# A change to a kernel

A Trainium2 kernel in raw Bass. Each change is traced through the code before it is run; then its result is given, and at the end why.

## The inputs

The reference program's inputs, by name, type and shape:

~~~text
x: float32 [100000, 128]
src: int32 [50000]
dst: int32 [50000]
edge_attr_16: float32 [50000, 16]
node_type_3: int32 [100000]
L0_gnn_Wv: float32 [128, 128]
L0_gnn_asv: float32 [128]
L0_gnn_adv: float32 [128]
L0_gnn_Wev: float32 [16, 128]
L0_gnn_aev: float32 [128]
L0_gnn_bv: float32 [128]
L0_gnn_Wr: float32 [128, 128]
L0_gnn_asr: float32 [128]
L0_gnn_adr: float32 [128]
L0_gnn_Wer: float32 [16, 128]
L0_gnn_aer: float32 [128]
L0_gnn_br: float32 [128]
L0_gnn_Wi: float32 [128, 128]
L0_gnn_asi: float32 [128]
L0_gnn_adi: float32 [128]
L0_gnn_Wei: float32 [16, 128]
L0_gnn_aei: float32 [128]
L0_gnn_bi: float32 [128]
~~~

## The kernel

This version passes the check below. Parts that the changes do not touch are left out, as marked.

~~~python
import concourse.bass as bass
from concourse import mybir
from contextlib import ExitStack
def gat_kernel(nc, x, src, dst, edge_attr, node_type, convs, out):
    fp32 = mybir.dt.float32
    i32 = mybir.dt.int32
    bf16 = mybir.dt.bfloat16
    ALU = mybir.AluOpType
    ACT = mybir.ActivationFunctionType
    X_AXIS = mybir.AxisListType.X
    N, C = x.shape
    E, ED = edge_attr.shape
    P = 128
    T = 3
    BIG = 1.0e30
    EPS = 1e-5
    TINY = 1e-16
    BJ = 8
    BLOCK = P * BJ
    FULL_BLOCKS = N // BLOCK
    TAIL_P = (N - FULL_BLOCKS * BLOCK) // BJ
    BLOCKS = FULL_BLOCKS + 1
    assert FULL_BLOCKS * BLOCK + TAIL_P * BJ == N
    SLOTS = 4
    BLOCK_LOOPS = FULL_BLOCKS // SLOTS
    U = 7
    LANE_EDGES = -(-E // (P * U * SLOTS)) * U * SLOTS
    GROUPS = LANE_EDGES // U
    FULL_LANES = E // LANE_EDGES
    LAST_LANE = E - FULL_LANES * LANE_EDGES
    assert FULL_LANES == P - 1 and 1 < LAST_LANE < LANE_EDGES
# ... lines 32 to 36 left out
    LATER = GROUPS - RING - DIRECT
# ... lines 38 to 40 left out
    ATTR_CHUNK = LANE_EDGES // 4
# ... lines 42 to 44 left out
    acc_rows = nc.dram_tensor("acc_rows", (P * LANE_EDGES, C), fp32).ap()
# ... lines 46 to 50 left out
    with ExitStack() as ctx:
# ... lines 52 to 55 left out
        def sem(name):
            return ctx.enter_context(nc.semaphore(name))
# ... lines 58 to 60 left out
        W3 = sb("W3", [P, T, C])
        WT = sb("WT", [P, T, C])
        We3 = sb("We3", [ED, T, C])
        WeT = sb("WeT", [P, T, ED])
        a_src = sb("a_src", [P, T])
        a_dst = sb("a_dst", [P, T])
        a_edge = sb("a_edge", [P, T])
        a_edge_bc = sb("a_edge_bc", [P, T, P])
        V_src = sb("V_src", [P, T])
        V_dst = sb("V_dst", [P, T])
        g_edge = sb("g_edge", [P, T, ED])
        bias_parts = sb("bias_parts", [T * REP, BJ * C], bf16)
        src_idx = sb("src_idx", [P, LANE_EDGES], i32)
        row_idx = sb("row_idx", [P, LANE_EDGES], i32)
        out_idx = sb("out_idx", [P, LANE_EDGES], i32)
        fix_idx = sb("fix_idx", [P, 1], i32)
        restart = sb("restart", [P, LANE_EDGES])
        head_end = sb("head_end", [P, LANE_EDGES])
        edge_score = sb("edge_score", [P, LANE_EDGES, T])
        M_all = sb("M_all", [P, LANE_EDGES + 1])
        S_all = sb("S_all", [P, LANE_EDGES + 1])
# ... lines 82 to 93 left out
        px = sb("px", [P, U, C])
# ... lines 95 to 101 left out
        rs = sb("rs", [P, BJ])
# ... lines 103 to 111 left out
        cols = sb("cols", [P, 6])
        cin = sb("cin", [P, 4])
        types = px[:, :, :].rearrange("p a c -> p (a c)")[:, 0:BLOCKS * BJ].bitcast(i32)\
            .rearrange("p (b j) -> p b j", j=BJ)
        dI = acc[:, 0, 0:4, :].rearrange("p a c -> p (a c)")[:, 0:LANE_EDGES].bitcast(i32)
        nI = acc[:, 1, 0:4, :].rearrange("p a c -> p (a c)")[:, 0:LANE_EDGES].bitcast(i32)
        pI = xst[:, 0, 0:4, :].rearrange("p a c -> p (a c)")[:, 0:LANE_EDGES].bitcast(i32)
        dF = xst[:, 1, 0:4, :].rearrange("p a c -> p (a c)")[:, 0:LANE_EDGES]
        nF = accT[:, 0, 0:LANE_EDGES]
        pF = accT[:, 1, 0:LANE_EDGES]
        hd = px[:, 0:4, :].rearrange("p a c -> p (a c)")[:, 0:LANE_EDGES]
        attr_c = acc[:, :, :, :].rearrange("p q u c -> p (q u c)")[:, 0:ATTR_CHUNK * ED]\
            .rearrange("p (j d) -> p j d", d=ED)
        attr_prod = accT[:, :, :].rearrange("p q n -> p (q n)")[:, 0:ATTR_CHUNK * ED]\
            .rearrange("p (j d) -> p j d", d=ED)
        ps_x = [pb("ps_x0"), pb("ps_x1")]
        ps_b = [pb("ps_b0"), pb("ps_b1")]
        ps_w = [pb("ps_w0"), pb("ps_w1")]
        banks = [*ps_w, *ps_b]
        ps_a = pb("ps_a")
        ps_o = pb("ps_o", 1024, bf16)
        s_const = sem("s_const")
        s_par = sem("s_par")
# ... lines 135 to 143 left out
        s_setT = sem("s_setT")
        s_setC = sem("s_setC")
# ... lines 146 to 172 left out
        e_rep = sem("e_rep")
        e_ohT_ps = sem("e_ohT_ps")
        e_ohT = sem("e_ohT")
        e_expo = sem("e_expo")
        e_exp = sem("e_exp")
        e_px = sem("e_px")
        e_acc = sem("e_acc")
        e_accT_ps = sem("e_accT_ps")
        e_accT = sem("e_accT")
        e_w = sem("e_w")
        e_w_used = sem("e_w_used")
        e_bsel = sem("e_bsel")
        e_bsel_used = sem("e_bsel_used")
        e_z = sem("e_z")
        e_var = sem("e_var")
        e_std = sem("e_std")
        e_norm_par = sem("e_norm_par")
        e_norm = sem("e_norm")
# ... lines 191 to 196 stand in the diff
        e_dve_a = sem("e_dve_a")
        e_dve_b = sem("e_dve_b")
        e_dve_c = sem("e_dve_c")
        e_dve_n = sem("e_dve_n")
        e_scan = sem("e_scan")
        s_dve_last = sem("s_dve_last")
        f_pe = sem("f_pe")
        f_dve = sem("f_dve")
        f_act = sem("f_act")
        f_rows = sem("f_rows")
        f_head = sem("f_head")
        f_out = sem("f_out")
        PAR_LOADS = 5 * T
        BIAS_LOADS = T
        block = ctx.enter_context(nc.Block())
        @block.sync
        def _(sp):
            def value(v):
# ... lines 215 to 231 left out
            flat = src[0:FULL_LANES * LANE_EDGES].rearrange("(p j) -> p j", j=LANE_EDGES)
            sp.dma_start(src_idx[0:112, :], flat[0:112, :]).then_inc(s_src, 16)
            sp.dma_start(src_idx[112:FULL_LANES, :], flat[112:FULL_LANES, :]).then_inc(s_src, 16)
            sp.dma_start(src_idx[FULL_LANES:P, 0:LAST_LANE],
                         src[FULL_LANES * LANE_EDGES:E].rearrange("(a j) -> a j", a=1)).then_inc(s_src, 16)
# ... lines 237 to 247 left out
            for t, (W, a_s, a_d, We, a_e, b) in enumerate(convs):
                sp.dma_start(W3[:, t, :], W).then_inc(s_par, 16)
                sp.dma_start(We3[:, t, :], We).then_inc(s_par, 16)
                for col, a in ((a_src, a_s), (a_dst, a_d), (a_edge, a_e)):
                    sp.dma_start(col[:, t:t + 1], a.rearrange("(c a) -> c a", a=1)).then_inc(s_par, 16)
            sp.wait_ge(s_pad, 7)
            first = FULL_LANES * LANE_EDGES
            for buf, shift in ((dI, 0), (nI, 1), (pI, -1)):
                body = dst[max(shift, 0):][0:FULL_LANES * LANE_EDGES].rearrange("(p j) -> p j", j=LANE_EDGES)
# ... lines 257 to 259 left out
                else:
                    sp.dma_start(buf[0:1, 1:LANE_EDGES],
                                 dst[0:LANE_EDGES - 1].rearrange("(a j) -> a j", a=1)).then_inc(s_dst, 16)
                    body = dst[LANE_EDGES - 1:first - 1].rearrange("(p j) -> p j", j=LANE_EDGES)
# ... lines 264 to 270 left out
            def node_step(b, i, k):
                known = isinstance(b, int)
                if (not known or b > 0) and (not known or b + 3 < BLOCKS):
                    load_block(b + 3, i + (1 if k > 0 else 0), (k + 3) % SLOTS, size(b + 3))
                if not known or b + 2 < BLOCKS:
                    store_rows(b + 2, (k + 2) % SLOTS, size(b + 2))
                if not known or b > 0:
                    store_out(b - 1, (k + 3) % SLOTS, size(b - 1))
            for b in range(2):
                store_rows(b, b, P)
            for b in range(SLOTS):
                node_step(b, 0, b)
            with sp.Fori(1, BLOCK_LOOPS - 1) as i:
                for k in range(SLOTS):
                    node_step(SLOTS * i + k, i, k)
            for b in range(SLOTS * (BLOCK_LOOPS - 1), BLOCKS + 1):
                node_step(b, b // SLOTS, b % SLOTS)
            kept = acc_rows.rearrange("(p j) c -> p j c", j=LANE_EDGES)
# ... lines 289 to 298 left out
            def announce(i, k):
                landed = value(16 * i)
                sp.wait_ge(s_refill[k], landed)
                sp.sem_inc(s_xs, 1)
# ... lines 303 to 306 left out
            with sp.Fori(2, LATER // SLOTS + 1) as i:
# ... lines 308 to 313 left out
            with sp.Fori(LATER // SLOTS + 1, GROUPS // SLOTS) as i:
                for k in range(SLOTS):
                    keep(SLOTS * i + k, k % 2)
            for q in range(2):
                sp.wait_ge(s_keep[q], 16 * (GROUPS // 2))
        @block.gpsimd
        def _(pool):
            pool.memset(src_idx[:, :], 0).then_inc(s_pad, 1)
            pool.memset(types[:, FULL_BLOCKS, :], 0).then_inc(s_pad, 1)
            pool.memset(ident[:, :], 0.0).then_inc(s_const, 1)
            pool.memset(own_j[:, :], 1.0).then_inc(s_const, 1)
            for v in (onehot3[:, :, :, :], bias_parts[:, :]):
                pool.memset(v, 0).then_inc(s_pad, 1)
            pool.wait_ge(s_const, 2)
            pool.affine_select(out=ident[:, :], in_=ident[:, :], compare_op=ALU.not_equal, fill=1.0,
                               base=0, pattern=[[-1, P]], channel_multiplier=1).then_inc(s_const, 1)
            pool.affine_select(out=own_j[:, :], in_=own_j[:, :], compare_op=ALU.is_ge, fill=0.0,
                               base=0, pattern=[[-T, BJ]], channel_multiplier=1).then_inc(s_const, 1)
            pool.wait_ge(s_const, 4)
            pool.affine_select(out=own_j[:, :], in_=own_j[:, :], compare_op=ALU.is_ge, fill=0.0,
                               base=T - 1, pattern=[[T, BJ]], channel_multiplier=-1).then_inc(s_const, 1)
            pool.memset(ones[:, :], 1.0).then_inc(s_const, 1)
            pool.iota(lane_base[:, :], [[0, 1]], base=-1, channel_multiplier=LANE_EDGES).then_inc(s_const, 1)
            for buf in (dI, nI, pI):
                pool.memset(buf, PAD_DST).then_inc(s_pad, 1)
            full = edge_attr[0:FULL_LANES * LANE_EDGES, :].rearrange("(p j) d -> p j d", j=LANE_EDGES)
            CHUNK_STEPS = T * (1 + ED.bit_length() - 1)
            def load_attr(c):
                lo, hi = c * ATTR_CHUNK, (c + 1) * ATTR_CHUNK
                if c == 0:
                    pool.wait_ge(s_idx, 1)
                    pool.wait_ge(s_setC, 2)
# ... lines 346 to 350 left out
                if n > 0:
                    e = FULL_LANES * LANE_EDGES + lo
                    pool.dma_start(attr_c[FULL_LANES:P, 0:n, :],
                                   edge_attr[e:e + n, :].rearrange("(a j) d -> a j d", a=1)).then_inc(s_attr, 16)
            def edge_scores(c):
# ... lines 356 to 359 left out
                for t in range(T):
                    pool.tensor_tensor(attr_prod, attr_c, g_edge[:, t, :].unsqueeze(1)
                                       .to_broadcast([P, ATTR_CHUNK, ED]), ALU.mult).then_inc(s_score, 1)
                    done += 1
                    pool.wait_ge(s_score, done)
                    half = ED // 2
                    while half:
                        into = attr_prod[:, :, 0:half] if half > 1 else edge_score[:, lo:hi, t:t + 1]
                        pool.tensor_tensor(into, attr_prod[:, :, 0:half], attr_prod[:, :, half:2 * half],
                                           ALU.add).then_inc(s_score, 1)
# ... lines 370 to 413 left out
            for g in range(RING):
# ... lines 415 to 417 left out
                if g >= 3:
                    src_landed(LATER + g - 3)
                    pool.sem_inc(s_xs, 1)
            for g in range(RING - 3, RING):
                src_landed(LATER + g)
                pool.sem_inc(s_xs, 1)
# ... lines 424 to 426 left out
            for g in range(GROUPS + LAG):
                if g < SLOTS:
                    pool.wait_ge(s_bsel_used, 2 * (BLOCKS - (BLOCKS - 1 - g) % SLOTS))
                if g < GROUPS:
# ... lines 431 to 435 left out
                if g == SLOTS:
                    for d in range(DIRECT):
                        src_landed(LATER + RING + d)
                        pool.sem_inc(s_xs, 1)
# ... lines 440 to 442 left out
                if g == GROUPS + LAG - 1:
                    pool.wait_ge(e_z, GROUPS)
                    gather(row_idx, 0, rows[:, 0, 0, :], node_rows, f_rows)
                    for q in range(2):
                        pool.wait_ge(s_keep[q], 16 * (GROUPS // 2))
# ... lines 448 to 450 left out
            for k in range(SLOTS):
                pool.wait_ge(s_sc[k], 16 * U * (GROUPS // SLOTS))
# ... lines 453 to 458 left out
        def _(pe):
            def transpose(o, i, n, eye=ident):
                return nc.tensor.transpose(o, i, eye[0:n, 0:n])
# ... lines 462 to 468 left out
                transpose(ps_o[0:T * REP, 0:p], onehot3[0:p, k % 2, :, :].rearrange("p r n -> p (r n)"), p,
                          ident_b).then_inc(s_ohT_ps, 1)
            def node_sums(b, i, k):
                p = size(b)
                pe.wait_ge(s_row_in[k], 16 * (i + 1))
                pe.wait_ge(s_ohT, b + 1)
                for h in range(2):
                    pe.wait_ge(s_bsel_used, back(2 * b, 3 - h))
                    bank = banks[2 * (k % 2) + h][0:p, :]
                    nc.tensor.matmul(bank, lhsT=onehotT[:, k % 2, 0:p],
                                     rhs=bias_parts[:, h * 4 * C:(h + 1) * 4 * C], start=True, stop=False)
                    nc.tensor.matmul(bank.rearrange("p (j c) -> p j c", c=C), lhsT=ident[0:p, 0:p],
                                     rhs=rows[0:p, k, 4 * h:4 * h + 4, 0:C], start=False, stop=True)\
                        .then_inc(s_bsel, 1)
            def node_step(b, i, k):
                node_sums(b, i, k)
                if not isinstance(b, int) or b + 1 < BLOCKS:
                    node_types(b + 1, (k + 1) % SLOTS)
# ... lines 487 to 508 stand in the diff
            def source_transposed(g, k):
                pe.wait_ge(s_staged, g + 1)
                for h, (lo, hi) in enumerate(((0, 4), (4, U))):
                    pe.wait_ge(e_accT, back(2 * g, 3 - h))
                    pe.wait_ge(e_xdT, back(2 * g, 1 - h))
                    for u in range(lo, hi):
                        last = transpose(ps_x[h][:, (u - lo) * P:(u - lo + 1) * P], xst[:, k % 2, u, :], P)
                    last.then_inc(e_xT_ps, 1)
            def source_scores(g, k):
                pe.wait_ge(e_xT, 2 * g + 2)
                pe.wait_ge(e_al_used, g)
# ... lines 520 to 525 stand in the diff
                node_step(b, b // SLOTS, b % SLOTS)
            pe.wait_ge(s_ohT, BLOCKS)
            pe.wait_ge(s_bsel_used, 2 * BLOCKS)
            def dst_transposed(g, i, k):
                pe.wait_ge(s_gr[k], 16 * U * (i + 1))
                for h, (lo, hi) in enumerate(((0, 4), (4, U))):
                    pe.wait_ge(e_xT, 2 * g + 1 + h)
                    for u in range(lo, hi):
                        last = transpose(ps_x[h][:, (u - lo) * P:(u - lo + 1) * P], rows[:, k, u, 0:C], P)
                    last.then_inc(e_xdT_ps, 1)
            def dst_scores(g):
                pe.wait_ge(e_xdT, 2 * g + 2)
                for u in range(U):
                    last = nc.tensor.matmul(ps_a[:, u * T:(u + 1) * T], lhsT=xdT[:, u * P:(u + 1) * P],
                                            rhs=V_dst[:, :], start=False, stop=u == U - 1)
                last.then_inc(e_al, 1)
            def types_transposed(g, k):
                pe.wait_ge(e_rep, g + 1)
                pe.wait_ge(e_ohT, g)
                transpose(ps_o[0:T * REP, 0:P], onehot3[:, k % 2, :, :].rearrange("p r n -> p (r n)"), P, ident_b)\
                    .then_inc(e_ohT_ps, 1)
            def sums_transposed(g, k):
                q = k % 2
                for h, (lo, hi) in enumerate(((0, 4), (4, U))):
                    pe.wait_ge(e_xdT, 2 * g + 3 + h if not isinstance(g, int) else min(2 * g + 3 + h, 2 * GROUPS))
                    pe.wait_ge(e_acc, U * g + hi)
                    for u in range(lo, hi):
                        last = transpose(ps_x[h][:, (u - lo) * P:(u - lo + 1) * P], acc[:, q, u, :], P)
                    last.then_inc(e_accT_ps, 1)
            def apply_w(g, k, tiles):
                q = k % 2
                for u in tiles:
# ... lines 558 to 564 left out
                    nc.tensor.matmul(banks[u % 4][:, 0:T * C], lhsT=accT[:, q, u * P:(u + 1) * P],
                                     rhs=W3[:, :, :].rearrange("p t c -> p (t c)"), start=True, stop=True)\
                        .then_inc(e_w, 1)
            def biases(g, k):
                pe.wait_ge(e_ohT, g + 1)
                pe.wait_ge(e_w_used, U * g)
                for h, (lo, hi) in enumerate(((0, 4), (4, U))):
                    nc.tensor.matmul(ps_b[h][:, 0:(hi - lo) * C], lhsT=onehotT[:, k % 2, :],
                                     rhs=bias_parts[:, lo * C:hi * C], start=True, stop=True).then_inc(e_bsel, 1)
            def edge_step(g, i, k):
                known = isinstance(g, int)
                if not known or g + 1 < GROUPS:
                    dst_scores(g + 1)
                if not known or g > 0:
                    apply_w(g - 1, (k + 3) % SLOTS, (4, 5, 6))
                if not known or g < GROUPS:
                    sums_transposed(g, k)
                    biases(g, k)
                    apply_w(g, k, (0, 1))
                    if not known or g + 2 < GROUPS:
                        source_transposed(g + 2, (k + 2) % SLOTS)
                    apply_w(g, k, (2, 3))
                    if not known or g + 1 < GROUPS:
                        types_transposed(g + 1, (k + 1) % SLOTS)
                    if not known or g + 2 < GROUPS:
                        dst_transposed(g + 2, i + (1 if k >= 2 else 0), (k + 2) % SLOTS)
                        source_scores(g + 2, (k + 2) % SLOTS)
# ... lines 592 to 597 left out
            for g in range(SLOTS):
                edge_step(g, 0, g)
            with pe.Fori(1, GROUPS // SLOTS - 1) as i:
                for k in range(SLOTS):
                    edge_step(SLOTS * i + k, i, k)
            for g in range(GROUPS - SLOTS, GROUPS + 1):
                edge_step(g, g // SLOTS, g % SLOTS)
            pe.wait_ge(f_dve, 1)
            for c in range(5):
                last = transpose(ps_x[c // 4][0:1, (c % 4) * P:(c % 4 + 1) * P], cols[:, c:c + 1], P)
            last.then_inc(f_pe, 1)
            pe.wait_ge(f_dve, 3)
            nc.tensor.matmul(ps_b[0][:, :], lhsT=ones[0:1, :], rhs=xT[0:1, 1, 0:4 * P], start=True, stop=True)
            nc.tensor.matmul(ps_b[1][:, 0:1], lhsT=xT[0:1, 1, 4 * P:5 * P], rhs=ones[0:1, 0:1],
                             start=True, stop=True).then_inc(f_pe, 1)
            transpose(ps_w[0][:, 0:P], acc[:, (GROUPS - 1) % 2, U - 1, :], P)
# ... lines 614 to 619 left out
            pe.wait_ge(f_dve, 4)
            nc.tensor.matmul(ps_w[1][:, 0:T * C], lhsT=accT[:, 0, 0:P], rhs=W3[:, :, :].rearrange("p t c -> p (t c)"),
                             start=True, stop=True).then_inc(f_pe, 1)
            pe.wait_ge(f_act, 3)
            nc.tensor.matmul(ps_a[:, 0:C], lhsT=onehotT[:, 0, :], rhs=bias_parts[:, 0:C],
                             start=True, stop=True).then_inc(f_pe, 1)
        @block.scalar
        def _(act):
            def copy(o, i):
                return nc.scalar.activation(o, i, ACT.Copy)
            def normalise(zz, q, first, n, p, done):
                for j in range(n):
                    last = nc.scalar.activation(zz[0:p, j, :], zz[0:p, j, :], ACT.Identity,
                                                bias=nbias[0:p, q, first + j:first + j + 1],
                                                scale=rstd[0:p, q, first + j:first + j + 1])
                last.then_inc(done, 1)
# ... lines 636 to 660 left out
            def node_step(b, i, k):
                known = isinstance(b, int)
                if not known or b > 0:
                    deviations(b - 1, (k + 3) % SLOTS)
                if not known or b + 1 < BLOCKS:
                    types_out(b + 1, (k + 1) % SLOTS)
                if not known or b + 2 < BLOCKS:
                    rows_types(b + 2, i + (1 if k >= 2 else 0), (k + 2) % SLOTS)
                    types_copied(b + 2, (k + 2) % SLOTS)
                if not known or b > 0:
                    layer_norm(b - 1, (k + 3) % SLOTS)
# ... lines 672 to 676 left out
            for b in range(SLOTS):
                node_step(b, 0, b)
            with act.Fori(1, BLOCK_LOOPS) as i:
                for k in range(SLOTS):
                    node_step(SLOTS * i + k, i, k)
# ... lines 682 to 687 left out
            def source_out(g, k):
                act.wait_ge(e_al, back(g, 1))
                for h, (lo, hi) in enumerate(((0, 4), (4, U))):
                    act.wait_ge(e_xT_ps, 2 * g + h + 1)
                    copy(xT[:, k % 2, lo * P:hi * P], ps_x[h][:, 0:(hi - lo) * P]).then_inc(e_xT, 1)
# ... lines 693 to 695 left out
            for b in range(SLOTS * BLOCK_LOOPS, BLOCKS + 1):
                node_step(b, b // SLOTS, b % SLOTS)
# ... lines 698 to 706 left out
            def dst_out(g):
                act.wait_ge(e_al, g)
                for h, (lo, hi) in enumerate(((0, 4), (4, U))):
                    act.wait_ge(e_xdT_ps, 2 * g + h + 1)
                    copy(xdT[:, lo * P:hi * P], ps_x[h][:, 0:(hi - lo) * P]).then_inc(e_xdT, 1)
            def acc_out(g, k, h):
# ... lines 713 to 716 left out
                copy(accT[:, k % 2, lo * P:hi * P], ps_x[h][:, 0:(hi - lo) * P]).then_inc(e_accT, 1)
# ... lines 718 to 721 left out
            def weighted(g, k):
# ... lines 723 to 725 left out
                for u in range(U):
                    nc.scalar.activation(px[:, u, :], xst[:, q, u, :], ACT.Copy,
# ... lines 728 to 735 left out
            def edge_step(g, i, k):
                known = isinstance(g, int)
                if not known or g >= 2:
                    edge_std(g - 2, (k + 2) % SLOTS)
                if not known or g + 2 < GROUPS:
                    stage(g + 2, (g + 2) % RING, (k + 2) % SLOTS)
                if not known or g < GROUPS:
                    acc_out(g, k, 0)
                if not known or g >= 2:
                    edge_norm(g - 2, (k + 2) % SLOTS)
                if not known or g < GROUPS:
                    acc_out(g, k, 1)
                if not known or g + 2 < GROUPS:
                    source_out(g + 2, (k + 2) % SLOTS)
                if not known or g + 1 < GROUPS:
                    types_copied(g + 1, i + (1 if k == SLOTS - 1 else 0), (k + 1) % SLOTS)
                    weights(g + 1, (k + 1) % SLOTS)
                if not known or g + 2 < GROUPS:
                    dst_out(g + 2)
                if not known or g + 1 < GROUPS:
                    weighted(g + 1, (k + 1) % SLOTS)
                    types_out(g + 1, (k + 1) % SLOTS)
# ... lines 758 to 764 left out
            for g in range(SLOTS):
                edge_step(g, 0, g)
            with act.Fori(1, GROUPS // SLOTS - 1) as i:
                for k in range(SLOTS):
                    edge_step(SLOTS * i + k, i, k)
            for g in range(GROUPS - SLOTS, GROUPS + 2):
                edge_step(g, g // SLOTS, g % SLOTS)
            act.wait_ge(f_dve, 2)
# ... lines 773 to 777 left out
            act.wait_ge(f_dve, 5)
            nc.scalar.activation(std[:, 0, 0:1], st[:, 0, 4, 0:1], ACT.Sqrt, bias=eps[:, :]).then_inc(f_act, 1)
            act.wait_ge(f_dve, 6)
            act.wait_ge(s_sc[0], 16 * U * (GROUPS // SLOTS))
            normalise(z[:, 0], 0, 0, 1, P, f_act)
        @block.vector
        def _(dve):
            tt = nc.vector.tensor_tensor
            ts = nc.vector.tensor_scalar
            stt = nc.vector.scalar_tensor_tensor
            class Order:
                def __init__(self, sem, base, total=None):
                    self.sem, self.base, self.total, self.n = sem, base, total, 0
                def done(self, instruction):
                    instruction.then_inc(self.sem, 1)
                    self.n += 1
                    return self.base + self.n
                def wait(self):
                    dve.wait_ge(self.sem, self.base + self.n)
                def link(self, instruction):
                    self.done(instruction)
                    self.wait()
                def end(self):
                    assert self.total in (None, self.n), self.n
            o = Order(s_dve_setup, 0)
            for v, value in ((eps[:, :], EPS), (M_all[:, 0:1], -BIG), (S_all[:, 0:1], 0.0),
                             (stats[:, :, :, :], 0.0)):
                o.done(nc.vector.memset(v, value))
            dve.wait_ge(s_const, 7)
            o.link(nc.vector.tensor_copy(ident_b[:, :], ident[:, :]))
            dve.wait_ge(s_bias, 16 * BIAS_LOADS)
            dve.wait_ge(s_pad, 4)
            for r in range(3):
                o.link(nc.vector.tensor_copy(bias_split[:, r, :], bias_rows[:, :]))
                if r < 2:
                    o.link(tt(bias_rows[:, :], bias_rows[:, :], bias_split[:, r, :], ALU.subtract))
                o.done(tt(bias_parts[r * REP:r * REP + BJ * T, :].rearrange("p (j c) -> p j c", c=C),
                          bias_split[:, r, :].unsqueeze(1).to_broadcast([BJ * T, BJ, C]),
                          own_j[:, :].unsqueeze(2).to_broadcast([BJ * T, BJ, C]), ALU.mult))
            o.wait()
            dve.wait_ge(s_types, 32)
            one = lambda t: onehot_all[:, :, :].rearrange("p b (j t) -> p b j t", t=T)[:, :, :, t]
            o.done(ts(one(0), types[:, :, :], 0.0, None, ALU.is_equal))
            o.done(ts(one(1), types[:, :, :], 1.0, None, ALU.is_equal))
# ... lines 822 to 828 stand in the diff
                dve.wait_ge(s_setT, 1)
                o.done(nc.vector.tensor_copy(WT[:, :, :].rearrange("p t c -> p (t c)"), ps_x[0][:, 0:T * C]))
# ... lines 831 to 855 stand in the diff
                o.done(nc.vector.tensor_copy(head_end[:, last:], hd[:, last:]))
                o.done(nc.vector.tensor_reduce(rs[:, 0:1], hd, X_AXIS, ALU.add))
# ... lines 858 to 863 stand in the diff
                o.done(tt(inner, inner, hd[:, last:], ALU.mult))
                o.wait()
                o.done(tt(nF, nF, pF, ALU.mult))
                o.done(ts(ends_here, inner, -1.0, 1.0, ALU.mult, ALU.add))
                o.wait()
                o.done(ts(nF, nF, -float(SKIP), float(SKIP), ALU.mult, ALU.add))
                o.done(tt(fix, ends_here, carries, ALU.mult))
                o.wait()
                o.done(tt(out_idx[:, :], nF, dF, ALU.add))
                o.done(ts(fix, fix, -float(SKIP), float(SKIP), ALU.mult, ALU.add))
                o.done(ts(row_idx[:, :], dF, float(N - 1), None, ALU.min))
                o.wait()
                o.link(tt(fix_idx[:, :], fix, dF[:, 0:1], ALU.add))
                dve.sem_inc(s_idx, 1)
            def block_statistics(o, zz, q, tiles, p):
                for j in tiles:
                    o.done(nc.vector.bn_stats(stats[0:p, q, j, :], zz[0:p, j, :]))
            def variances(o, q, n, done):
                o.wait()
# ... lines 883 to 885 left out
                o.done(tt(v(0), f(1), f(4), ALU.add))
                o.done(tt(v(2), f(2), f(5), ALU.add))
                o.wait()
                o.link(stt(v(3), v(1), 0.25, v(1), ALU.mult, ALU.mult))
                stt(v(4), v(2), 1.0 / C, v(3), ALU.mult, ALU.add).then_inc(done, 1)
            def norm_scale(o, q, n):
                o.done(nc.vector.reciprocal(rstd[:, q, 0:n], std[:, q, 0:n]))
            def norm_bias(o, q, n, done):
                o.wait()
                stt(nbias[:, q, 0:n], st[:, q, 0, 0:n], -0.5, rstd[:, q, 0:n], ALU.mult, ALU.mult)\
                    .then_inc(done, 1)
            def node_step(b, i, k):
                known = isinstance(b, int)
                this, last = not known or b < BLOCKS, not known or b > 0
                p = P if not known or b < FULL_BLOCKS else TAIL_P
                q = k % 2
                scale_order = Order(s_node_np, b - 1, 1)
                order = Order(s_node_st, 12 * b, 12)
                def residual(h):
                    dve.wait_ge(s_bsel, 2 * b + h + 1)
                    stt(z[0:p, k, 4 * h:4 * h + 4, :],
                        banks[2 * q + h][0:p, :].rearrange("p (j c) -> p j c", c=C), 0.0,
                        rows[0:p, k, 4 * h:4 * h + 4, 0:C], ALU.max, ALU.add).then_inc(s_bsel_used, 1)
                if this:
                    dve.wait_ge(s_out[k], 16 * i)
                    dve.wait_ge(s_row_in[k], 16 * (i + 1))
                    residual(0)
                if last:
                    dve.wait_ge(s_std, b)
                    norm_scale(scale_order, 1 - q, BJ)
                if this:
                    residual(1)
                if last:
                    norm_bias(scale_order, 1 - q, BJ, s_norm_par)
                if this:
                    dve.wait_ge(s_bsel_used, 2 * b + 1)
                    block_statistics(order, z[:, k], q, range(4), p)
                    dve.wait_ge(s_bsel_used, 2 * b + 2)
# ... lines 924 to 934 stand in the diff
                node_step(b, b // SLOTS, b % SLOTS)
            dve.wait_ge(s_norm, BLOCKS)
            dve.wait_ge(s_score, 61)
            for k in range(SLOTS):
                dve.wait_ge(s_out[k], 16 * ((BLOCKS - 1 - k) // SLOTS + 1))
            nc.vector.memset(acc[:, 1, U - 1, :], 0.0).then_inc(e_zero, 1)
            dve.wait_ge(e_zero, 1)
            def columns(t, g, n=U):
                return t[:, bass.ds(g * U, n)]
            def exponents(g, i, k, o, part):
                q = k % 2
                sc = score[:, q, 0:U]
                M_new = M_all[:, bass.ds(g * U + 1, U)]
                if part == 0:
                    dve.wait_ge(s_gr[k], 16 * U * (i + 1))
                    dve.wait_ge(e_al, g + 1)
                    tt(prod[:, q, 0:U, :], ps_a[:, 0:U * T].rearrange("p (j t) -> p j t", t=T),
                       edge_score[:, bass.ds(g * U, U), :], ALU.add).then_inc(e_al_used, 1)
                    return
                if part == 1:
                    dve.wait_ge(e_al_used, g + 1)
                    o.done(tt(prod[:, q, 0:U, :], prod[:, q, 0:U, :], rows[:, k, 0:U, C:ROW], ALU.mult))
                    return
                o.wait()
                if part == 2:
                    o.done(nc.vector.tensor_reduce(sc, prod[:, q, 0:U, :], X_AXIS, ALU.add))
                elif part == 3:
                    o.done(stt(sc, sc, 0.2, sc, ALU.mult, ALU.max))
                elif part == 4:
                    o.done(nc.vector.tensor_tensor_scan(M_new, columns(restart, g), sc, columns(M_all, g, 1),
                                                        ALU.add, ALU.max))
                elif part == 5:
                    o.done(tt(expo[:, q, 0, :], columns(M_all, g), columns(restart, g), ALU.add))
# ... lines 968 to 971 left out
            def state_sums(g, q):
                dve.wait_ge(e_exp, g + 1)
                nc.vector.tensor_tensor_scan(S_all[:, bass.ds(g * U + 1, U)], fp[:, q, 0, :], fp[:, q, 1, :],
                                             columns(S_all, g, 1), ALU.mult, ALU.add).then_inc(e_scan, 1)
            def add_source(g, q, u):
# ... lines 977 to 979 left out
                stt(acc[:, q, u, :], before, fp[:, q, 0, u:u + 1], px[:, u, :], ALU.mult, ALU.add)\
                    .then_inc(e_acc, 1)
            def divisors(g, k, o, part):
                q = k % 2
                if part == 0:
                    dve.wait_ge(e_scan, g + 1)
                    o.done(ts(rs[:, 0:U], S_all[:, bass.ds(g * U + 1, U)], TINY, None, ALU.add))
                elif part == 1:
                    o.wait()
                    o.done(nc.vector.reciprocal(rs[:, 0:U], rs[:, 0:U]))
                else:
                    o.wait()
                    o.done(tt(kk[:, q, :, :], rows[:, k, 0:U, C:ROW],
                              rs[:, 0:U].unsqueeze(2).to_broadcast([P, U, T]), ALU.mult))
            def residuals(g, k, h):
                lo, hi = (0, 4) if h == 0 else (4, U)
                dve.wait_ge(e_bsel, 2 * g + h + 1)
                tt(z[:, k, lo:hi, :], ps_b[h][:, 0:(hi - lo) * C].rearrange("p (j c) -> p j c", c=C),
                   rows[:, k, lo:hi, 0:C], ALU.add).then_inc(e_bsel_used, 1)
            def edge_step(g, i, k):
                known = isinstance(g, int)
                this, last = not known or g < GROUPS, not known or 0 < g <= GROUPS
                before, ahead = not known or g > 1, not known or g + 1 < GROUPS
                q, lk, nk = k % 2, (k + 3) % SLOTS, (k + 1) % SLOTS
                ni = i + (1 if k == SLOTS - 1 else 0)
                sums = Order(e_dve_b, 3 * g, 3)
                norm = Order(e_dve_n, g - 2, 1)
                outs = Order(e_dve_c, 25 * (g - 1), 25)
                expos = Order(e_dve_a, 6 * (g + 1), 6)
# ... lines 1009 to 1012 left out
                if last:
# ... lines 1014 to 1016 left out
                for r, (tiles, t) in enumerate(rounds):
                    if this and 1 <= r <= U:
                        add_source(g, q, r - 1)
                    for u in tiles if last else ():
# ... lines 1021 to 1024 left out
                        ins = stt(z[:, lk, u, :], banks[u % 4][:, t * C:(t + 1) * C], kk[:, 1 - q, u, t:t + 1],
                                  z[:, lk, u, :], ALU.mult, ALU.add)
# ... lines 1027 to 1039 left out
                if last:
                    dve.wait_ge(e_w_used, U * g)
                    stt(z[:, lk, 0:U, :], z[:, lk, 0:U, :], 0.0, rows[:, lk, 0:U, 0:C], ALU.max, ALU.add)\
                        .then_inc(e_z, 1)
                if ahead:
                    exponents(g + 1, ni, nk, expos, 1)
                if this:
                    dve.wait_ge(s_sc[k], 16 * U * i)
                    residuals(g, k, 0)
                if ahead:
                    exponents(g + 1, ni, nk, expos, 2)
                if this:
                    residuals(g, k, 1)
                if last:
                    dve.wait_ge(e_z, g)
                for u in range(U):
                    if ahead and u < 5:
                        exponents(g + 1, ni, nk, expos, 3 + u)
                    if last:
# ... lines 1059 to 1064 stand in the diff
            for g in range(SLOTS):
                edge_step(g, 0, g)
# ... lines 1067 to 1083 stand in the diff
            headMx, headSx = row[:, 5 * P:6 * P], row[:, 6 * P:7 * P]
            factor = lambda j: xT[0:1, 0, j * P:(j + 1) * P]
            expd = lambda j: xT[0:1, 1, j * P:(j + 1) * P]
            dve.wait_ge(f_pe, 1)
            o.done(nc.vector.tensor_copy(row[:, 0:4 * P], ps_x[0][0:1, :]))
            o.done(ts(through, ps_x[1][0:1, 0:P], -1.0, BIG, ALU.add, ALU.mult))
            o.done(nc.vector.memset(Kbuf[:, 0:1], -BIG))
            o.done(nc.vector.memset(Sbuf[:, 0:1], 0.0))
            o.wait()
            o.link(nc.vector.tensor_tensor_scan(Kbuf[:, 1:], through, tailM, -BIG, ALU.add, ALU.max))
            o.link(tt(factor(0), Kbuf[:, 0:P], through, ALU.add))
            o.link(tt(factor(0), factor(0), Kbuf[:, 1:], ALU.subtract))
            o.link(tt(factor(1), tailM, Kbuf[:, 1:], ALU.subtract))
            o.link(tt(headMx, Kbuf[:, 0:P], headM, ALU.max))
            o.link(tt(factor(2), Kbuf[:, 0:P], headMx, ALU.subtract))
            o.link(tt(factor(3), headM, headMx, ALU.subtract))
            dve.sem_inc(f_dve, 1)
            dve.wait_ge(f_act, 1)
            o.link(tt(tailS, tailS, expd(1), ALU.mult))
            o.link(nc.vector.tensor_tensor_scan(Sbuf[:, 1:], expd(0), tailS, 0.0, ALU.mult, ALU.add))
# ... lines 1104 to 1118 stand in the diff
            o.link(tt(bc(1), ps_w[0][:, 0:P], bc(1), ALU.mult))
            o.link(nc.vector.tensor_tensor_scan(carry[:, 1:], bc(0), bc(1), 0.0, ALU.mult, ALU.add))
            o.link(tt(bc(3), ps_w[0][:, P:2 * P], bc(3), ALU.mult))
            o.link(tt(bc(2), carry[:, 0:P], bc(2), ALU.mult))
            o.link(tt(whole, bc(2), bc(3), ALU.add))
            dve.sem_inc(f_dve, 1)
            dve.wait_ge(f_rows, 16)
            o.link(ts(kk[:, 0, 0, :], rows[:, 0, 0, C:ROW], rs[:, 0:1], None, ALU.mult))
            dve.wait_ge(f_pe, 6)
            dve.wait_ge(s_sc[0], 16 * U * (GROUPS // SLOTS))
            o.link(tt(z[:, 0, 0, :], ps_a[:, 0:C], rows[:, 0, 0, 0:C], ALU.add))
            for t in range(T):
                o.link(stt(z[:, 0, 0, :], ps_w[1][:, t * C:(t + 1) * C], kk[:, 0, 0, t:t + 1], z[:, 0, 0, :],
                           ALU.mult, ALU.add))
            o.link(stt(z[:, 0, 0, :], z[:, 0, 0, :], 0.0, rows[:, 0, 0, 0:C], ALU.max, ALU.add))
            block_statistics(o, z[:, 0], 0, (0,), P)
            variances(o, 0, 1, f_dve)
            dve.wait_ge(f_act, 4)
            norm_scale(o, 0, 1)
            norm_bias(o, 0, 1, f_dve)
# ... lines 1139 to 1156 left out
~~~

## The check

Each version is built for the chip and then run in the instruction-level simulator with its race detector on. The run must end, and the outputs must be finite and agree with the reference within bounds. A version can fail by a data race, a semaphore race, a deadlock, NaN or inf, wrong values, a read of memory that it has not written, or a refusal by the build. The simulator fills memory that was never written with NaN and refuses most reads of bytes that still belong to an earlier tile.

## Change 1, to the kernel above

~~~diff
--- before.py
+++ after.py
@@ -191,6 +191,7 @@
         s_dve_setup = sem("s_dve_setup")
         s_dve_par = sem("s_dve_par")
         s_dve_flags = sem("s_dve_flags")
+        s_dve_states = sem("s_dve_states")
         s_node_st = sem("s_node_st")
         s_node_np = sem("s_node_np")
         e_zero = sem("e_zero")
@@ -487,22 +488,23 @@
             node_types(0, 0)
             for b in range(SLOTS):
                 node_step(b, 0, b)
-            pe.wait_ge(s_const, 6)
-            pe.wait_ge(s_par, 16 * PAR_LOADS)
-            for t in range(T):
-                transpose(ps_x[0][:, t * C:(t + 1) * C], W3[:, t, :], P)
-            for t in range(T):
-                last = transpose(ps_x[1][:, t * ED:(t + 1) * ED], We3[:, t, :], ED)
-            last.then_inc(s_setT, 1)
-            pe.wait_ge(s_setC, 1)
-            for t in range(T):
-                nc.tensor.matmul(ps_a[:, t:t + 1], lhsT=WT[:, t, :], rhs=a_src[:, t:t + 1], start=True, stop=True)
-                nc.tensor.matmul(ps_a[:, T + t:T + t + 1], lhsT=WT[:, t, :], rhs=a_dst[:, t:t + 1],
-                                 start=True, stop=True)
-                last = nc.tensor.matmul(ps_a[:, 64 + t * ED:64 + (t + 1) * ED], lhsT=a_edge_bc[:, t, :],
-                                        rhs=WeT[:, t, :], start=True, stop=True)
-            last.then_inc(s_setT, 1)
-            pe.wait_ge(s_setC, 2)
+                if b == 1:
+                    pe.wait_ge(s_const, 6)
+                    pe.wait_ge(s_par, 16 * PAR_LOADS)
+                    for t in range(T):
+                        transpose(ps_x[0][:, t * C:(t + 1) * C], W3[:, t, :], P)
+                    for t in range(T):
+                        last = transpose(ps_x[1][:, t * ED:(t + 1) * ED], We3[:, t, :], ED)
+                    last.then_inc(s_setT, 1)
+                if b == 3:
+                    pe.wait_ge(s_setC, 1)
+                    for t in range(T):
+                        nc.tensor.matmul(ps_a[:, t:t + 1], lhsT=WT[:, t, :], rhs=a_src[:, t:t + 1], start=True, stop=True)
+                        nc.tensor.matmul(ps_a[:, T + t:T + t + 1], lhsT=WT[:, t, :], rhs=a_dst[:, t:t + 1],
+                                         start=True, stop=True)
+                        last = nc.tensor.matmul(ps_a[:, 64 + t * ED:64 + (t + 1) * ED], lhsT=a_edge_bc[:, t, :],
+                                                rhs=WeT[:, t, :], start=True, stop=True)
+                    last.then_inc(s_setT, 1)
             with pe.Fori(1, BLOCK_LOOPS) as i:
                 for k in range(SLOTS):
                     node_step(SLOTS * i + k, i, k)
@@ -520,6 +522,7 @@
                 for u in range(U):
                     nc.tensor.matmul(ps_a[:, u * T:(u + 1) * T], lhsT=xT[:, k % 2, u * P:(u + 1) * P],
                                      rhs=V_src[:, :], start=u == 0, stop=False)
+            pe.wait_ge(s_setC, 2)
             source_transposed(0, 0)
             source_scores(0, 0)
             for b in range(SLOTS * BLOCK_LOOPS, BLOCKS):
@@ -822,7 +825,7 @@
             o.wait()
             o.link(tt(one(2), one(0), one(1), ALU.add))
             ts(one(2), one(2), -1.0, 1.0, ALU.mult, ALU.add).then_inc(s_onehots, 1)
-            def transformed_parameters(o):
+            def transposed_parameters(o):
                 dve.wait_ge(s_par, 16 * PAR_LOADS)
                 for t in range(T):
                     o.done(ts(a_edge_bc[:, t, :], ones[:, :], a_edge[:, t:t + 1], None, ALU.mult))
@@ -831,25 +834,27 @@
                 o.wait()
                 nc.vector.tensor_copy(WeT[:, :, :].rearrange("p t c -> p (t c)"), ps_x[1][:, 0:T * ED])\
                     .then_inc(s_setC, 1)
+            def projections(o):
                 dve.wait_ge(s_setT, 2)
                 o.done(nc.vector.tensor_copy(V_src[:, :], ps_a[:, 0:T]))
                 o.done(nc.vector.tensor_copy(V_dst[:, :], ps_a[:, T:2 * T]))
                 o.wait()
                 nc.vector.tensor_copy(g_edge[:, :, :].rearrange("p t c -> p (t c)"), ps_a[:, 64:64 + T * ED])\
                     .then_inc(s_setC, 1)
+            last = LANE_EDGES - 1
+            carries, inner, ends_here, fix = (cin[:, c:c + 1] for c in range(4))
             def edge_flags(o):
                 dve.wait_ge(s_dst, 16 * 9)
                 for f, i in ((dF, dI), (nF, nI), (pF, pI)):
                     o.done(nc.vector.tensor_copy(f, i))
                 o.wait()
-                last = LANE_EDGES - 1
-                carries, inner, ends_here, fix = (cin[:, c:c + 1] for c in range(4))
                 o.done(ts(hd, dF, dF[:, 0:1], None, ALU.is_equal))
                 o.done(tt(carries, pF[:, 0:1], dF[:, 0:1], ALU.is_equal))
                 o.done(tt(restart[:, :], pF, dF, ALU.not_equal))
                 o.wait()
                 o.done(ts(restart[:, :], restart[:, :], -BIG, None, ALU.mult))
                 o.done(tt(pF, nF, dF, ALU.not_equal))
+            def head_flags(o):
                 o.wait()
                 o.done(nc.vector.memset(restart[:, 0:1], -BIG))
                 o.done(tt(head_end[:, 0:last], hd[:, 0:last], pF[:, 0:last], ALU.mult))
@@ -858,6 +863,7 @@
                 o.done(tt(cols[:, 4:5], carries, hd[:, last:], ALU.mult))
                 o.done(ts(nF, hd, carries, None, ALU.mult))
                 o.done(ts(inner, pF[:, last:], -1.0, 1.0, ALU.mult, ALU.add))
+            def edge_indices(o):
                 o.wait()
                 o.done(tt(head_idx[:, :], lane_base[:, :], rs[:, 0:1], ALU.add))
                 o.done(ts(nF, nF, -1.0, 1.0, ALU.mult, ALU.add))
@@ -924,11 +930,20 @@
                     block_statistics(order, z[:, k], q, range(4, BJ), p)
                     variances(order, q, BJ, s_var)
                     order.end()
-            for b in range(SLOTS):
-                node_step(b, 0, b)
-            transformed_parameters(Order(s_dve_par, 0))
-            edge_flags(Order(s_dve_flags, 0))
-            with dve.Fori(1, BLOCK_LOOPS) as i:
+            par, flags = Order(s_dve_par, 0), Order(s_dve_flags, 0)
+            for b in range(2 * SLOTS):
+                node_step(b, b // SLOTS, b % SLOTS)
+                if b == 1:
+                    transposed_parameters(par)
+                if b == 2:
+                    edge_flags(flags)
+                if b == 3:
+                    head_flags(flags)
+                if b == 4:
+                    projections(par)
+                if b == 5:
+                    edge_indices(flags)
+            with dve.Fori(2, BLOCK_LOOPS) as i:
                 for k in range(SLOTS):
                     node_step(SLOTS * i + k, i, k)
             for b in range(SLOTS * BLOCK_LOOPS, BLOCKS + 1):
@@ -1059,6 +1074,13 @@
                         block_statistics(outs, z[:, lk], 1 - q, (u,), P)
                 if last:
                     variances(outs, 1 - q, U, e_var)
+            def lane_states(o):
+                hM = px[:, 0:4, :].rearrange("p a c -> p (a c)")[:, 0:LANE_EDGES]
+                for c, v in ((2, M_all), (3, S_all)):
+                    o.link(tt(hM, v[:, 1:], head_end[:, :], ALU.mult))
+                    o.link(nc.vector.tensor_reduce(cols[:, c:c + 1], hM, X_AXIS, ALU.add))
+                    o.link(nc.vector.tensor_copy(cols[:, c - 2:c - 1], v[:, LANE_EDGES:]))
+                dve.sem_inc(f_dve, 1)
             o = Order(e_dve_a, 0)
             for part in range(8):
                 exponents(0, 0, 0, o, part)
@@ -1067,17 +1089,14 @@
             with dve.Fori(1, GROUPS // SLOTS - 1) as i:
                 for k in range(SLOTS):
                     edge_step(SLOTS * i + k, i, k)
-            for g in range(GROUPS - SLOTS, GROUPS + 2):
+            for g in range(GROUPS - SLOTS, GROUPS):
+                edge_step(g, g // SLOTS, g % SLOTS)
+            lane_states(Order(s_dve_states, 0))
+            for g in range(GROUPS, GROUPS + 2):
                 edge_step(g, g // SLOTS, g % SLOTS)
             o = Order(s_dve_last, 0)
             dve.wait_ge(e_z, GROUPS)
             dve.wait_ge(e_accT, 2 * GROUPS)
-            hM = px[:, 0:4, :].rearrange("p a c -> p (a c)")[:, 0:LANE_EDGES]
-            for c, v in ((2, M_all), (3, S_all)):
-                o.link(tt(hM, v[:, 1:], head_end[:, :], ALU.mult))
-                o.link(nc.vector.tensor_reduce(cols[:, c:c + 1], hM, X_AXIS, ALU.add))
-                o.link(nc.vector.tensor_copy(cols[:, c - 2:c - 1], v[:, LANE_EDGES:]))
-            dve.sem_inc(f_dve, 1)
             row = xst[0:1, 0, :, :].rearrange("p a c -> p (a c)")
             tailM, tailS, headM, headS, through = (row[:, c * P:(c + 1) * P] for c in range(5))
             Kbuf, Sbuf = xT[0:1, 0, 512:512 + P + 1], xT[0:1, 0, 704:704 + P + 1]
@@ -1104,15 +1123,14 @@
             o.link(tt(headSx, Sbuf[:, 0:P], expd(2), ALU.mult))
             o.link(tt(headS, headS, expd(3), ALU.mult))
             o.link(tt(headS, headS, headSx, ALU.add))
-            o.link(ts(headS, headS, TINY, None, ALU.add))
-            o.link(nc.vector.reciprocal(expd(4), headS))
+            o.link(ts(expd(4), headS, TINY, None, ALU.add))
             dve.sem_inc(f_dve, 1)
             dve.wait_ge(f_pe, 2)
             bc = lambda j: xT[:, 0, j * P:(j + 1) * P]
             carry = px[:, 0:2, :].rearrange("p a c -> p (a c)")[:, 0:P + 1]
             whole = accT[:, 0, 0:P]
             o.done(nc.vector.tensor_copy(xT[:, 0, 0:4 * P], ps_b[0][:, :]))
-            o.done(nc.vector.tensor_copy(rs[:, 0:1], ps_b[1][:, 0:1]))
+            o.done(nc.vector.reciprocal(rs[:, 0:1], ps_b[1][:, 0:1]))
             o.done(nc.vector.memset(carry[:, 0:1], 0.0))
             o.wait()
             dve.wait_ge(f_pe, 3)
~~~

### Trace

1. Hunks in order.
 - One new semaphore, `s_dve_states`.
 - PE: the parameter transposes (`ps_x`) move after `node_step(1)` and the `ps_a` projections after `node_step(3)`. `wait_ge(s_setC, 2)` moves to just before `source_transposed(0, 0)`.
 - DVE: `transformed_parameters` is split into `transposed_parameters` and `projections`, and `edge_flags` into three functions. `last`, `carries`, `inner`, `ends_here`, `fix` move one scope up.
 - DVE: blocks 0 to 7 are unrolled with the pieces after b = 1, 2, 3, 4, 5. The loop starts at 2.
 - DVE: `lane_states` (scratch `px`, outputs `cols`, `f_dve` +1) runs after step GROUPS-1 instead of after step GROUPS+1 and the waits on `e_z` and `e_accT`.
 - DVE tail: TINY is added into `expd(4)`, and the reciprocal is taken from `ps_b[1]` into `rs`.

2. Do the split counters still count correctly? `par, flags` are two `Order` objects created once, so `n` carries across calls. `edge_flags` ends with `restart` and `pF` pending, and `head_flags` opens with `o.wait()` for both before `memset(restart[:, 0:1])` and the product with `pF`. `head_flags` ends with `rs`, `nF` and `inner` pending; `edge_indices` opens with `o.wait()`. In `projections`, `o.wait()` precedes the `g_edge` copy, whose increment makes `s_setC` 2, so `V_src` and `V_dst` are complete by then.

3. Names: `head_flags` and `edge_indices` read `last`, `carries`, `inner`, `fix` from the enclosing function. `node_step` and `edge_step` assign a local `last`, which does not touch the outer one. No printed line at the outer level rebinds these before b = 5.

4. Do state bytes survive between pieces? `rs[:, 0:1]` lives from b = 3 to b = 5. Printed node code on DVE writes `z`, `stats`, `st`, `rstd`, `nbias`; `variances` writes `v(...)`, used as `st`. `rs` is written only by `divisors`, `head_flags` and the tail. `hd` is `px`, `nF`/`pF` are `accT`, and `dF` is in `xst`. Pool's overlays `attr_c` and `attr_prod` begin after `pool.wait_ge(s_idx, 1)`, still raised after the last link. The `types` overlay in `px` is read only for the one-hots, earlier in setup, with a wait on `one(0)` and `one(1)`, before `hd` is written. ACT's `stage(0)` comes after its node loop, which needs DVE blocks beyond 5 given a loop of several trips; its own wait is in left-out lines.

5. Deadlock in the setup?
 - DVE after b = 1 waits `s_setT` 1. PE raises it after its step 1, needing `s_par` (DMAs that SP issues before its node steps), `s_const` 6 (Pool, no dependence), and `node_types(2)`, fed by ACT step 0's `types_copied(2)`. None needs DVE block 2.
 - DVE after b = 2 waits `s_dst` 144. SP issues those loads after `s_pad` 7: `src_idx`, `types`, two, and three pads, 7 in all, before Pool blocks.
 - PE after its step 3 waits `s_setC` 1, raised by DVE after b = 1.
 - DVE after b = 4 waits `s_setT` 2. PE step 3 includes `node_types(4)`, fed by ACT step 2, needing block 4's load, issued in SP step 1 once slot 0 is free. DVE is already past blocks 0 to 4, so every input exists.
 - DVE block 4 itself needs PE's block 4 sums, which PE issues after its `s_setT` 2 increment, so there is no circle.
 - Pool's wait on `s_idx` comes later than before, but node steps on SP, ACT, PE and DVE read nothing that Pool makes at that stage in the printed lines.

6. PSUM in the setup. `ps_x` and `ps_a` are not in `banks`, and node types use `ps_o`, so node work does not meet them. PE's next write of `ps_x` and `ps_a` is in `source_transposed(0, 0)` and `source_scores(0, 0)`, after `s_setC` 2: all DVE copies are finished. `a_edge_bc` and WT are waited before the `s_setC` 1 increment. Closed by the moved wait. The `ps_a` matmuls are each start and stop on their own, so clearing bits harms no partial sum.

7. DVE unroll: b = 4..7 gives i = 1 and k = 0..3, the values of the old loop's first trip. The new loop begins at 2, so nothing is skipped or repeated. The source loop ran from 1 with a `BLOCK_LOOPS - 1` bound elsewhere, which suggests several trips.

8. `lane_states` scratch: does `tt(hM, ...)` overwrite `px` while it is read or still to be read? The last ACT writer is `weighted(GROUPS-1)` in ACT step GROUPS-2 (guard `g + 1 < GROUPS`). Its data is consumed by `add_source` in DVE step GROUPS-1. Steps GROUPS and GROUPS+1 have `this` false, so no later `px` read. `hM` lies in px tiles 0 to 3; `add_source` of tiles 4 to 6 chains on the preceding acc value with `e_acc`, the wait being in left-out lines 977-979. With that dependent chain, tiles 0 to 3 have been read.

9. Are `M_all` and `S_all` final? `M_new` for GROUPS-1 is written in step GROUPS-2 (`exponents(g + 1)`, part 4), and part 5 waits for it. The last `S_all` scan raises `e_scan` to GROUPS; `divisors` part 0 waits for `g + 1` = GROUPS. Its counter `Order(e_dve_b, 3 * g, 3)` belongs to the same step, though the call is in left-out lines. Every intermediate in `lane_states` is linked, including the reuse of `hM` for c = 3.

10. Removed waits: `f_dve` 1 formerly implied `e_accT` 2·GROUPS and `e_z` GROUPS. PE, on `f_dve` 1, writes `ps_x[0]` and `ps_x[1]`. Could ACT still be copying there? The last user is `sums_transposed(GROUPS-1)`, copied by `acc_out` into `accT`. PE's step GROUPS runs `apply_w(GROUPS-1, (4, 5, 6))`, which reads `accT` tiles 4 to 6, the second copy; its wait is in lines 558-564. `source_transposed` and `dst_transposed` stop at g + 2 < GROUPS. So PE itself has seen both copies before the `cols` transposes. `ps_b` and `ps_w` are touched only after `f_dve` 3, and DVE reaches that past its own `e_z` and `e_accT` waits.

11. `f_dve` values: 1 from `lane_states`, 2 after the factors, 3 after `expd(4)`; the same numbers as before. Value 2 needs `f_pe` 1, which PE gives after its wait for 1, so no other increment can satisfy that wait. `cols[:, 0:4]` have no second writer in sight, and column 4 comes from `head_flags`.

12. Tail arithmetic: formerly 1/(headS + TINY) was carried across partitions by a K = 1 matmul with `ones`. Now the sum is carried and inverted after: same value, to fp32 rounding. TINY keeps it nonzero. `expd(4)` is columns 512 to 640 of `xT[0:1, 1]`, the matmul's lhsT. VectorE may read fp32 PSUM and write SBUF, per the Trainium skill's PSUM page; `dve.wait_ge(f_pe, 2)` precedes, and `o.wait()` follows before `rs` is used.

13. Weighing: no printed line opens a race or circle. The riskiest new access is the early `f_dve` 1 letting PE write `ps_x`, closed by PE's own dependence of `apply_w` on `e_accT`; next is `hM` over `px`, closed by the `e_acc` chain. Both rest partly on left-out waits that each data dependence requires. The forecast is a pass.

Verdict before the run: it passes the check (chance of passing: 85 in 100).

### Result

The version passed the check.

## Why change 1 passed

A near version deadlocked:

~~~text
DeadlockException: Deadlock detected!
simulate(): machine quiescent with 17 timeline(s) still parked — deadlock:
  core 0 I-4625: parked on SemWait { wait: SyncWait { sync_type: semaphore, id: 113, ant_name: Some("s_setC"), wait_mode: sem_ge_imm, wait_value: Some(2), wait_reg: None }, receive_overhead_ns: 12 }
  core 0 I-6986: parked on SemWait { wait: SyncWait { sync_type: semaphore, id: 131, ant_name: Some("s_bsel"), wait_mode: sem_ge_imm, wait_value: Some(9), wait_reg: None }, receive_overhead_ns: 7 }
[cut]
~~~

From that version to this one:

~~~diff
--- before.py
+++ after.py
@@ -506,5 +506,4 @@
                                                 rhs=WeT[:, t, :], start=True, stop=True)
                     last.then_inc(s_setT, 1)
-                    pe.wait_ge(s_setC, 2)
             with pe.Fori(1, BLOCK_LOOPS) as i:
                 for k in range(SLOTS):
@@ -524,4 +523,5 @@
                     nc.tensor.matmul(ps_a[:, u * T:(u + 1) * T], lhsT=xT[:, k % 2, u * P:(u + 1) * P],
                                      rhs=V_src[:, :], start=u == 0, stop=False)
+            pe.wait_ge(s_setC, 2)
             source_transposed(0, 0)
             source_scores(0, 0)
~~~

The change could most easily have broken in how the setup pieces interleave with the node blocks. DVE now calls `projections(par)`, whose last copy raises `s_setC` to 2, only after `node_step(4)`. That step's `residual(0)` waits for `s_bsel` at 2·4 + 0 + 1 = 9. PE adds two per block, so blocks 0 to 3 give 8, and the ninth comes from block 4, the first trip of `pe.Fori(1, BLOCK_LOOPS)`.

In the near version, `pe.wait_ge(s_setC, 2)` stands under `if b == 3`, before that loop. PE waits for `projections`, and DVE waits for PE's block 4. The message prints both sides: I-4625 parked on `s_setC` at 2 (likely PE) and I-6986 parked on `s_bsel` at 9 (likely DVE).

In this version the wait stands before `source_transposed(0, 0)`, after the loop. PE reaches block 4 while DVE still owes the projections. The wait still precedes PE's next writes of `ps_x` and `ps_a` and its first read of `V_src`, so DVE's copies are complete.

The deciding rule comes from the code: a wait must not precede, on its own queue, the work that its increment depends on. Before change 1 the same wait before the loop was safe, because `transformed_parameters` ran right after DVE's block 3.

The trace in hindsight. The forecast was right. Step 5 decided it: PE issues its block 4 sums after raising `s_setT` to 2, with nothing left between that waits on DVE's projections. It did not name the moved wait there; step 6 credited that wait only with protecting PSUM, and step 13 ranked the early `f_dve` and `hM` as riskier.

One phrase in step 5 is false. It says SP's `s_pad` 7 is reached "before Pool blocks", but Pool first passes `wait_ge(s_const, 2)` and `wait_ge(s_const, 4)`. Its own four earlier increments meet them, so the conclusion stands.

Steps 4, 8, 9 and 10 rested partly on left-out lines, and step 7 guessed the trip count. The passing run shows no fault there in the simulator; a chip was not run.

To carry over. When setup work is split between unrolled steps on two engines, compare the step after which one engine raises the semaphore with the step before which the other waits for it. A wait placed ahead of work that the raising engine needs first closes a circle.
